# A change to a kernel

A Trainium2 kernel in raw Bass. Each change is traced through the code before it is run; then its result is given, and at the end why.

## The inputs

From the reference program:

~~~python
kernel_name = 'mk_gps_d1_gnn_r8_c3a2b9'
~~~

The reference program's inputs, by name, type and shape:

~~~text
x: float32 [384, 1024]
src: int32 [6144]
dst: int32 [6144]
edge_type_5: int32 [6144]
L0_gnn_edge_type_weights: float32 [4]
L0_gnn_wq: float32 [1024, 1024]
L0_gnn_bq: float32 [1024]
L0_gnn_wk: float32 [1024, 1024]
L0_gnn_bk: float32 [1024]
L0_gnn_wv: float32 [1024, 1024]
L0_gnn_bv: float32 [1024]
L0_gnn_wiq: float32 [1024, 1024]
L0_gnn_biq: float32 [1024]
L0_gnn_wik: float32 [1024, 1024]
L0_gnn_bik: float32 [1024]
L0_gnn_wiv: float32 [1024, 1024]
L0_gnn_biv: float32 [1024]
L0_gnn_wo: float32 [1024, 1024]
L0_gnn_bo: float32 [1024]
L0_mix_Wq: float32 [1024, 1024]
L0_mix_Wk: float32 [1024, 1024]
L0_mix_Wv: float32 [1024, 1024]
L0_mix_Wo: float32 [1024, 1024]
L0_mix_Wf: float32 [256, 64]
L0_ffn_Wr: float32 [1024, 8]
L0_ffn_br: float32 [8]
L0_ffn_W1: float32 [8, 1024, 2048]
L0_ffn_b1: float32 [8, 2048]
L0_ffn_W2: float32 [8, 2048, 1024]
L0_ffn_b2: float32 [8, 1024]
~~~

## The kernel

This version passes the check below. Parts that the changes do not touch are left out, as marked.

~~~python
from contextlib import ExitStack
import concourse.bass as bass
from concourse import mybir
F32 = mybir.dt.float32
F32R = mybir.dt.float32r
BF16 = mybir.dt.bfloat16
I32 = mybir.dt.int32
U32 = mybir.dt.uint32
ALU = mybir.AluOpType
ACT = mybir.ActivationFunctionType
AX = mybir.AxisListType
P = 128
N = 384
NT = N // P
DM = 1024
KT = DM // P
H = 16
HD = DM // H
FD = 256
E = 6144
EB = 3
ET = E // P // EB
NE = 8
DF = 2048
FT = DF // P
C = 144
ROUNDS = -(-N // C)
EPS = 1e-5
NEG = -1e30
SCALE = HD ** -0.5
PIECE = KT * P
UNIT = 2 * PIECE
RAW = 4
TURN = 2 * RAW
SPLIT = 4
AHEAD = 3
BANKS = 4
TURNS = 11
LAYER_PIECES = TURNS * TURN
PROJ_PIECES = 9 * TURN
F_TURNS = 2 * FT * KT * P // PIECE // TURN
F_PIECES = F_TURNS * TURN
F_GROUPS = FT + KT
COMBINE_STEPS = 9
EDGE_STEPS = 26
F_BANKS = 12
def build(nc, x, edges, etw, bias, wall, wf, wr, br, wffn, bffn, yrows, out):
    with ExitStack() as ctx:
        def sb(name, shape, dt=F32):
            return ctx.enter_context(nc.sbuf_tensor(name, shape, dt))
        def sem(name):
            return ctx.enter_context(nc.semaphore(name))
        bank = [ctx.enter_context(nc.psum_tensor(f"bank{i}", [P, 512], F32)) for i in range(2 * BANKS)]
        raw = sb("raw", [P, RAW, UNIT])
        whi = sb("whi", [P, SPLIT, PIECE], F32R)
        wlo = sb("wlo", [P, SPLIT, PIECE], F32R)
        x_tok = sb("x_tok", [P, NT, DM])
        a_hi = sb("a_hi", [P, KT * N], F32R)
        a_lo = sb("a_lo", [P, KT * N], F32R)
        t_hi = sb("t_hi", [P, KT * N], F32R)
        t_lo = sb("t_lo", [P, KT * N], F32R)
        dense = sb("dense", [P, 3 * KT, N])
        v_tok = sb("v_tok", [P, NT, H, HD + 1])
        mo = sb("mo", [P, NT * DM])
        mask8 = sb("mask8", [P, NT, N])
        xg = sb("xg", [P, KT, 2, C], F32R)
        pick = sb("pick", [P, NT, C], F32R)
        ident = sb("ident", [P, P])
        later = sb("later", [P, P])
        later16 = sb("later16", [P, P], BF16)
# ... lines 71 to 77 left out
        bcur = sb("bcur", [P, F_GROUPS])
# ... lines 79 to 84 left out
        sel16 = sb("sel16", [P, NT, NE], BF16)
        posi = sb("posi", [P, 2, NT], I32)
        over = sb("over", [P, 1], I32)
        A_hi, A_lo = (a[:, :].rearrange("p (k n) -> p k n", k=KT) for a in (a_hi, a_lo))
        T_hi, T_lo = (a[:, :].rearrange("p (k n) -> p k n", k=KT) for a in (t_hi, t_lo))
        X_hi, X_lo = (a[:, :].rearrange("p (t d) -> p t d", t=NT) for a in (a_hi, a_lo))
        h_hi, h_lo = (a[:, 0:FT * C].rearrange("p (k c) -> p k c", k=FT) for a in (t_hi, t_lo))
        mo_t = mo[:, :].rearrange("p (t d) -> p t d", t=NT)
        dflat = dense[:, :, :].rearrange("p k n -> p (k n)")
        free_d = dflat[:, 2 * KT * N:3 * KT * N]
# ... lines 95 to 110 left out
        zero16 = mo[:, 2832:2832 + N // 2].bitcast(BF16)
        diag = mo[:, 2 * NT * N:2 * NT * N + P]
        kv = [sb(f"kv{i}", [P, 2, HD + 1]) for i in range(2)]
        h_raw = dflat[:, 0:4 * C].rearrange("p (b c) -> p b c", b=4)
        yT = dflat[:, 1024:1024 + KT * C].rearrange("p (k c) -> p k c", k=KT)
        pick_a = dflat[:, 2304:2304 + NT * C].rearrange("p (t c) -> p t c", t=NT)
        y_main = dflat[:, 3072:4096]
        y_rest = dflat[:, 4096:5120]
        yg = [dflat[:, 5120:6144], dflat[:, 6144:7168], dflat[:, 7168:8192],
              dflat[:, 8192:9216], dflat[:, 0:1024], dflat[:, 1024:2048]]
        in_x = sem("in_x")
        in_small = sem("in_small")
        in_edges = sem("in_edges")
        raw_in = [sem(f"raw_in{i}") for i in range(RAW)]
        consts = sem("consts")
        hi_done = sem("hi_done")
        lo_done = sem("lo_done")
        used = sem("used")
# ... lines 129 to 136 left out
        gp_full = sem("gp_full")
# ... lines 138 to 165 left out
        av_done = sem("av_done")
        x2T_ready = sem("x2T_ready")
        xl_ready = sem("xl_ready")
        xl_hi = sem("xl_hi")
        xlT_ready = sem("xlT_ready")
        logits = sem("logits")
        cent = sem("cent")
# ... lines 173 to 176 left out
        b_ready = sem("b_ready")
        pick_ready = sem("pick_ready")
        pick_steps = sem("pick_steps")
        h_split = sem("h_split")
        f_full = sem("f_full")
        f_free = sem("f_free")
        f_evicted = sem("f_evicted")
        hraw_free = sem("hraw_free")
        y_in = sem("y_in")
        y_all = sem("y_all")
        rows_ready = sem("rows_ready")
# ... lines 188 to 203 left out
        gp = {(name, i): n for n, (name, i, _) in enumerate(gp_order)}
        gp_by = [e.split("+")[-1] for _, _, e in gp_order]
        def gp_bank(name, i):
            return bank[BANKS + gp[name, i] % BANKS]
        def gp_take(eng, name, i):
            n = gp[name, i] - BANKS
            if n >= 0:
                eng.wait_ge(gp_act if gp_by[n] == "act" else gp_dve, gp_by[:n + 1].count(gp_by[n]))
        def gp_wait(eng, name, i):
            eng.wait_ge(gp_full, gp[name, i] + 1)
        def halves(k):
            return raw[:, (k // 2) % RAW, (k % 2) * PIECE:(k % 2 + 1) * PIECE]
        def feature(h, i):
            b = gp_bank("feat", 4 * h + i)
            if i < 2:
                return qf[h % 2][:, i, :], b[:, 0:N]
            if i == 2:
                return kf[h % 2][:, 0:2, :], b[:, :].rearrange("p (t f) -> p t f", t=2)
            return kf[h % 2][:, 2, :], b[:, 0:FD]
        block = ctx.enter_context(nc.Block())
        @block.sync
        def _(sp):
            for t in range(NT):
                sp.dma_start(x_tok[:, t, :], x[t]).then_inc(in_x, 16)
            for dst, src in ((biases[:, :], bias), (wr_sb[:, :, :], wr), (br_sb[:, :], br), (etw_sb[:, :], etw),
                             (wf_sb[0:HD, :], wf), (wf_sb[HD:P, :], wf), (bffn_sb[:, :, :], bffn)):
                sp.dma_start(dst, src).then_inc(in_small, 16)
            with sp.Fori(0, TURNS) as turn:
                for s in range(RAW):
                    sp.wait_ge(lo_done, turn * TURN + 2 * s + 2)
                    sp.dma_start(raw[:, s, :], wall[bass.ds(turn * RAW + s, 1)].rearrange("a p n -> (a p) n")).then_inc(raw_in[s], 16)
            def expert(g, e):
                for q in range(F_TURNS):
                    for s in range(RAW):
                        sp.wait_ge(lo_done, g * F_PIECES + LAYER_PIECES + q * TURN + 2 * s + 2)
                        sp.dma_start(raw[:, s, :], wffn[bass.ds(e * (F_TURNS * RAW) + q * RAW + s, 1)].rearrange("a p n -> (a p) n")).then_inc(raw_in[s], 16)
            with sp.Fori(0, NE) as g:
                expert(g, g)
            sp.wait_ge(routed, 1)
            more = sp.value_load(over[0:1, 0:1])
            with sp.If(more > 0):
                with sp.Fori(1, ROUNDS) as r:
                    with sp.Fori(0, NE) as e:
                        expert(r * NE + e, e)
                sp.wait_ge(fin, NT * ROUNDS)
            for t in range(NT):
                sp.wait_ge(fin, t + 1)
                sp.dma_start(out[t], x_tok[:, t, :]).then_inc(stored, 16)
            sp.wait_ge(stored, 16 * NT)
        @block.gpsimd
        def _(pool):
            pool.memset(ident[:, :], 0.0).then_inc(consts, 1)
            pool.memset(later[:, :], 1.0).then_inc(consts, 1)
            pool.memset(ones16[:, :], 1.0).then_inc(consts, 1)
# ... lines 258 to 279 left out
            pool.dma_start(ecol_i, edges).then_inc(in_edges, 16)
            def expert(g, e):
                pool.wait_ge(f_evicted, g * F_GROUPS + BANKS)
                pool.tensor_copy(bcur[:, :], bffn_sb[:, bass.ds(e, 1), :].rearrange("p a g -> p (a g)")).then_inc(b_ready, 1)
            def fetch(r):
                pool.wait_ge(y_all, r + 1)
                pool.wait_ge(rows_ready, r + 1)
                pool.sem_inc(fetching, 1)
                for t in range(NT):
                    for c in range(2):
                        pool.indirect_dma_start(out=yg[2 * t + c], out_offset=None, in_=yrows,
                                                in_offset=bass.IndirectOffsetOnAxis(ap=posi[:, c, t:t + 1].bitcast(U32), axis=0)).then_inc(got[2 * t + c], 16)
            pool.wait_ge(in_small, 16 * 7)
            pool.wait_ge(routed, 1)
            with pool.Fori(0, NE) as g:
                expert(g, g)
            more = pool.value_load(over[0:1, 0:1])
# ... lines 297 to 303 left out
        def _(act):
            seq = [0]
            def link(ins):
                seq[0] += 1
                ins.then_inc(act_seq, 1)
                act.wait_ge(act_seq, seq[0])
            act.sem_inc(f_evicted, BANKS)
            def hi(turn, k, first):
                if k % 2 == 0:
                    act.wait_ge(raw_in[(k // 2) % RAW], (turn + k // TURN + 1) * 16)
                act.wait_ge(used, first + k + 1)
                act.activation(whi[:, k % SPLIT, :], halves(k), ACT.Copy).then_inc(hi_done, 1)
            act.wait_ge(var_ready, 1)
            act.activation(small[:, 8:8 + NT], small[:, 4:4 + NT], ACT.Sqrt).then_inc(std_ready, 1)
            for k in range(AHEAD):
                hi(0, k, 0)
            for i in range(KT):
                gp_wait(act, "xnT", i)
                act.activation(A_hi[:, i, :], gp_bank("xnT", i)[:, 0:N], ACT.Copy).then_inc(hi_copy, 1)
            with act.Fori(0, EB) as m:
                for j in range(TURN):
# ... lines 325 to 363 left out
            for h in range(H + 2):
# ... lines 365 to 370 left out
                if 1 <= h <= H:
# ... lines 372 to 374 left out
                    elif g == 0:
                        act.wait_ge(gp_full, gp["moT", KT - 1] + 1)
                    for t in range(NT):
                        gp_wait(act, "probT", NT * g + t)
                        act.activation(probT[g % 2][:, t, :], gp_bank("probT", NT * g + t)[:, 0:N], ACT.Copy).then_inc(gp_act, 1)
                if h >= 2 and h % 2 == 1:
                    c = (h - 2) // 2
                    act.wait_ge(av_full, 2 * c + 2)
                    act.activation(T_hi[:, c, :], bank[c % 2][:, 0:N], ACT.Copy).then_inc(av_hi, 1)
            for i in range(2 * TURN - AHEAD):
                hi(9, i + AHEAD, PROJ_PIECES)
            act.wait_ge(var_ready, 2)
            act.activation(small[:, 8:8 + NT], small[:, 4:4 + NT], ACT.Sqrt).then_inc(std_ready, 1)
            act.wait_ge(xl_ready, 1)
            for i in range(KT):
                gp_wait(act, "xlT", i)
                act.activation(dense[:, i, :], gp_bank("xlT", i)[:, 0:N], ACT.Copy).then_inc(gp_act, 1)
            act.activation(a_hi[:, :], mo[:, :], ACT.Copy).then_inc(xl_hi, 1)
            act.wait_ge(cent, 1)
            act.activation(rt[:, 1], rt[:, 0], ACT.Exp).then_inc(rexp, 1)
            def expert(g, e):
                turn0 = g * F_TURNS + TURNS
                first = g * F_PIECES + LAYER_PIECES
                for k in range(AHEAD):
                    hi_f(turn0, k, first)
                for i in range(KT):
                    act.wait_ge(f_full, g * F_BANKS + i + 1 + BANKS)
                    act.activation(xg[:, i, :, :], bank[BANKS + i % BANKS][:, 0:2 * C].rearrange("p (a c) -> p a c", a=2),
                                   ACT.Copy).then_inc(f_free, 1)
                act.wait_ge(b_ready, g + 1)
                for i in range(FT):
                    act.wait_ge(used, first + i + 1 + SPLIT)
                    act.wait_ge(hraw_free, g * FT + i + 1)
                    act.activation(h_raw[:, i % 4, :], bank[i % BANKS][:, 0:C], ACT.Relu,
                                   bias=bcur[:, i:i + 1]).then_inc(f_evicted, 1)
                    hi_f(turn0, i + AHEAD, first)
                for i in range(KT):
                    act.wait_ge(used, first + FT + 2 * i + 2 + SPLIT)
                    act.activation(yT[:, i, :], bank[i % BANKS][:, 0:C], ACT.Identity,
                                   bias=bcur[:, FT + i:FT + i + 1]).then_inc(f_evicted, 1)
                    for k in range(FT + 2 * i + AHEAD, FT + 2 * i + AHEAD + 2):
                        if k < F_PIECES:
                            hi_f(turn0, k, first)
                act.wait_ge(y_in, g * 32 + 32)
                for i in range(2):
                    act.wait_ge(f_full, g * F_BANKS + KT + 1 + i + BANKS)
                    act.activation(y_main[:, i * 512:(i + 1) * 512], bank[BANKS + i][:, :], ACT.Copy).then_inc(f_free, 1)
                for i in range(2):
                    act.wait_ge(f_full, g * F_BANKS + KT + 3 + i + BANKS)
                    act.activation(y_rest[0:C - P, i * 512:(i + 1) * 512], bank[BANKS + 2 + i][0:C - P, :], ACT.Copy).then_inc(f_free, 1)
                act.wait_ge(f_free, g * F_BANKS + F_BANKS + BANKS)
                act.dma_start(yrows[bass.ds(e * C, P), :], y_main).then_inc(y_in, 16)
                act.dma_start(yrows[bass.ds(e * C + P, C - P), :], y_rest[0:C - P, :]).then_inc(y_in, 16)
            def hi_f(turn0, k, first):
                if k % 2 == 0:
                    act.wait_ge(raw_in[(k // 2) % RAW], (turn0 + k // TURN + 1) * 16)
                act.wait_ge(used, first + k + 1)
                act.activation(whi[:, k % SPLIT, :], halves(k), ACT.Copy).then_inc(hi_done, 1)
            act.sem_inc(f_free, BANKS)
            act.sem_inc(y_in, 32)
            with act.Fori(0, NE) as g:
                expert(g, g)
            act.wait_ge(y_in, NE * 32 + 32)
            act.sem_inc(y_all, 1)
# ... lines 439 to 448 left out
        def _(pe):
            def piece(k, dst, rhs_hi, rhs_lo, start, stop, n=KT):
                w_hi = whi[:, k % SPLIT, :].rearrange("p (c o) -> p c o", c=n)
                w_lo = wlo[:, k % SPLIT, :].rearrange("p (c o) -> p c o", c=n)
                for c in range(n):
                    pe.matmul(dst, w_hi[:, c, :], rhs_hi[:, c, :], start=(start and c == 0), stop=False)
                    pe.matmul(dst, w_hi[:, c, :], rhs_lo[:, c, :], start=False, stop=False)
                    last = pe.matmul(dst, w_lo[:, c, :], rhs_hi[:, c, :], start=False, stop=(stop and c == n - 1))
                return last
# ... lines 458 to 597 left out
            for i in range(KT):
                gp_take(pe, "xlT", i)
                for t in range(NT):
                    last = pe.transpose(gp_bank("xlT", i)[:, t * P:(t + 1) * P], mo_t[:, t, i * P:(i + 1) * P], ident[:, :])
                last.then_inc(gp_full, 1)
            gp_take(pe, "logit", 0)
            pe.wait_ge(gp_act, gp_by[:gp["xlT", KT - 1] + 1].count("act"))
            for t in range(NT):
                for i in range(KT):
                    last = pe.matmul(gp_bank("logit", 0)[:, t * NE:(t + 1) * NE], dense[:, i, t * P:(t + 1) * P], wr_sb[:, i, :],
                                     start=(i == 0), stop=(i == KT - 1))
            last.then_inc(gp_full, 1)
            gp_take(pe, "rank", 0)
            pe.wait_ge(sel_ready, 1)
            for t in range(NT + 1):
                for s in range(min(t + 1, NT)):
                    last = pe.matmul(gp_bank("rank", 0)[:, t * NE:(t + 1) * NE], (later16 if s == t else ones16)[:, :], sel16[:, s, :],
                                     start=(s == 0), stop=(s == min(t, NT - 1)))
            last.then_inc(gp_full, 1)
            pe.wait_ge(xl_hi, 2)
            pe.wait_ge(gp_dve, gp_by.count("dve"))
            def expert(g, e):
                first = g * F_PIECES + LAYER_PIECES
                pe.wait_ge(pick_ready, g + 1)
                for i in range(KT):
                    pe.wait_ge(f_free, g * F_BANKS + i + 1)
                    for a, src in enumerate((X_hi, X_lo)):
                        for t in range(NT):
                            last = pe.matmul(bank[BANKS + i % BANKS][:, a * C:(a + 1) * C], src[:, t, i * P:(i + 1) * P],
                                             pick[:, t, :], start=(t == 0), stop=(t == NT - 1))
                    last.then_inc(f_full, 1)
                pe.wait_ge(f_free, g * F_BANKS + KT + BANKS)
                for i in range(FT):
                    pe.wait_ge(lo_done, first + i + 1 + TURN)
                    pe.wait_ge(f_evicted, g * F_GROUPS + i + 1)
                    piece(i, bank[i % BANKS][:, 0:C], xg[:, :, 0, :], xg[:, :, 1, :], True, True).then_inc(used, 1)
                pe.wait_ge(hraw_free, g * FT + FT + BANKS)
                for i in range(KT):
                    pe.wait_ge(f_evicted, g * F_GROUPS + FT + i + 1)
                    for a in range(2):
                        k = FT + 2 * i + a
                        pe.wait_ge(lo_done, first + k + 1 + TURN)
                        piece(k, bank[i % BANKS][:, 0:C], h_hi[:, a * KT:(a + 1) * KT, :], h_lo[:, a * KT:(a + 1) * KT, :],
                              a == 0, a == 1).then_inc(used, 1)
                for part, cols in enumerate((slice(0, P), slice(P, C))):
                    rows = cols.stop - cols.start
                    for i in range(2):
                        n = KT + 2 * part + i
                        pe.wait_ge(f_evicted, g * F_GROUPS + FT + 4 * i + 4 + BANKS)
                        pe.wait_ge(f_free, g * F_BANKS + n + 1)
                        for c in range(4):
                            last = pe.transpose(bank[BANKS + n % BANKS][0:rows, c * P:(c + 1) * P], yT[:, 4 * i + c, cols], ident[:, :])
                        last.then_inc(f_full, 1)
            pe.sem_inc(f_full, BANKS)
            with pe.Fori(0, NE) as g:
                expert(g, g)
            pe.wait_ge(routed, 1)
# ... lines 655 to 660 left out
        def _(dve):
            seq = [0]
            def link(ins):
                seq[0] += 1
                ins.then_inc(dve_seq, 1)
                dve.wait_ge(dve_seq, seq[0])
            dve.sem_inc(lo_done, TURN)
            dve.sem_inc(evicted, BANKS)
            dve.sem_inc(hraw_free, BANKS)
            def lo(k, first):
                dve.wait_ge(hi_done, first + k + 1)
                dve.tensor_tensor(wlo[:, k % SPLIT, :], halves(k), whi[:, k % SPLIT, :].bitcast(F32), ALU.subtract).then_inc(lo_done, 1)
            def normalize(n):
                mv = small[:, 12:12 + 2 * NT].rearrange("p (t a) -> p t a", a=2)
# ... lines 675 to 683 left out
                link(last)
                dve.tensor_scalar(small[:, 4:4 + NT], mv[:, :, 1], EPS, None, ALU.add).then_inc(var_ready, 1)
                dve.wait_ge(std_ready, n + 1)
                r = small[:, 0:NT]
# ... lines 688 to 715 left out
                def step(ins):
                    steps[0] += 1
                    ins.then_inc(edup_done, 1)
                    dve.wait_ge(edup_done, m * EDGE_STEPS + steps[0])
# ... lines 720 to 823 left out
            for h in range(H + 3):
# ... lines 825 to 845 left out
                if h >= 3 and h % 2 == 1:
                    c = (h - 3) // 2
                    dve.wait_ge(av_hi, c + 1)
                    dve.tensor_tensor(T_lo[:, c, :], bank[c % 2][:, 0:N], T_hi[:, c, :].bitcast(F32), ALU.subtract).then_inc(av_done, 1)
            for i in range(KT):
                dve.wait_ge(used, PROJ_PIECES + 2 * i + 2 + SPLIT)
                dve.tensor_scalar(dense[:, i, :], bank[i % BANKS][:, 0:N], biases[:, 6 * KT + i:6 * KT + i + 1], None, ALU.add)\
                   .then_inc(evicted, 1)
                for k in range(2 * i + AHEAD, 2 * i + AHEAD + 2):
                    if k < 2 * TURN:
                        lo(k, PROJ_PIECES)
            for i in range(2 * NT):
                gp_wait(dve, "x2", i)
                r = x_tok[:, i // 2, (i % 2) * 512:(i % 2 + 1) * 512]
                dve.tensor_tensor(r, gp_bank("x2", i)[:, :], r, ALU.add).then_inc(gp_dve, 1)
            dve.wait_ge(gp_dve, gp_by[:gp["x2", 2 * NT - 1] + 1].count("dve"))
            normalize(1)
            gp_wait(dve, "logit", 0)
            lg = gp_bank("logit", 0)[:, 0:NT * NE].rearrange("p (t e) -> p t e", t=NT)
            cen, ex, prb, srt, sel0, sel1, pos, tm = (rt[:, i] for i in range(8))
            mx = small[:, 52:52 + NT].rearrange("p (t a) -> p t a", a=1)
            brb = br_sb[:, :].rearrange("p (a e) -> p a e", a=1).to_broadcast([P, NT, NE])
            dve.tensor_tensor(cen, lg, brb, ALU.add).then_inc(gp_dve, 1)
            dve.wait_ge(gp_dve, gp_by[:gp["logit", 0] + 1].count("dve"))
            link(dve.tensor_reduce(mx, cen, AX.X, ALU.max))
            dve.tensor_tensor(cen, cen, mx.to_broadcast([P, NT, NE]), ALU.subtract).then_inc(cent, 1)
            dve.wait_ge(rexp, 1)
            link(dve.tensor_reduce(mx, ex, AX.X, ALU.add))
# ... lines 874 to 897 left out
            cnt = small[:, 62:63]
            dve.tensor_reduce(cnt, gp_bank("rank", 0)[:, NT * NE:(NT + 1) * NE], AX.X, ALU.max).then_inc(gp_dve, 1)
            dve.wait_ge(gp_dve, gp_by.count("dve"))
            dve.tensor_scalar(over[:, :], cnt, float(C), None, ALU.is_gt).then_inc(routed, 1)
            dve.wait_ge(xl_hi, 1)
            dve.tensor_tensor(a_lo[:, :], mo[:, :], a_hi[:, :].bitcast(F32), ALU.subtract).then_inc(xl_hi, 1)
            def expert(g, e):
                first = g * F_PIECES + LAYER_PIECES
                dve.wait_ge(f_full, g * F_BANKS + BANKS)
                for t in range(NT):
                    dve.tensor_scalar(pick_a[:, t, :], slot_iota[:, :], small[:, 56 + t:57 + t], None, ALU.is_equal).then_inc(pick_steps, 1)
                dve.wait_ge(pick_steps, g * (NT + 1) + NT)
                for t in range(NT):
                    last = dve.scalar_tensor_tensor(out=pick[:, t, :], in0=slot_iota[:, :], scalar=small[:, 59 + t:60 + t],
                                                    in1=pick_a[:, t, :], op0=ALU.is_equal, op1=ALU.add)
                last.then_inc(pick_ready, 1)
                dve.wait_ge(pick_ready, g + 1)
                dve.tensor_scalar(slot_iota[:, :], slot_iota[:, :], float(C), None, ALU.add).then_inc(pick_steps, 1)
                for k in range(AHEAD):
                    lo(k, first)
                for i in range(FT):
                    dve.wait_ge(f_evicted, g * F_GROUPS + i + 1 + BANKS)
                    if i == 0:
                        dve.wait_ge(used, first + SPLIT)
                    dve.tensor_copy(h_hi[:, i, :], h_raw[:, i % 4, :]).then_inc(h_split, 1)
                    dve.wait_ge(h_split, g * FT + i + 1)
                    dve.tensor_tensor(h_lo[:, i, :], h_raw[:, i % 4, :], h_hi[:, i, :].bitcast(F32), ALU.subtract).then_inc(hraw_free, 1)
                    lo(i + AHEAD, first)
                for k in range(FT + AHEAD, F_PIECES):
                    lo(k, first)
                dve.wait_ge(pick_steps, (g + 1) * (NT + 1))
            round_pos = small[:, 136:136 + 2 * NT]
            below = small[:, 142:142 + 2 * NT]
            here = small[:, 148:148 + 2 * NT]
            weight = small[:, 154:154 + 2 * NT]
            def combine(r):
                steps = [0]
                def step(ins):
                    steps[0] += 1
                    ins.then_inc(combine_steps, 1)
                    dve.wait_ge(combine_steps, r * COMBINE_STEPS + steps[0])
                step(dve.tensor_scalar(below, round_pos, float(NE * C), None, ALU.is_lt))
                step(dve.tensor_scalar(here, round_pos, 0.0, None, ALU.is_ge))
                step(dve.tensor_tensor(here, here, below, ALU.mult))
                step(dve.tensor_tensor(below, round_pos, here, ALU.mult))
                dve.tensor_copy(posi[:, :, :], below.rearrange("p (c t) -> p c t", c=2)).then_inc(rows_ready, 1)
                step(dve.tensor_tensor(weight.rearrange("p (c t) -> p c t", c=2), here.rearrange("p (c t) -> p c t", c=2),
                                       rt[:, 3, :, 0:2].rearrange("p t c -> p c t"), ALU.mult))
                step(dve.tensor_scalar(round_pos, round_pos, float(-NE * C), None, ALU.add))
                for t in range(NT):
                    for c in range(2):
                        dve.wait_ge(got[2 * t + c], 16 * r + 16)
                        ins = dve.scalar_tensor_tensor(out=x_tok[:, t, :], in0=yg[2 * t + c], scalar=weight[:, c * NT + t:c * NT + t + 1],
                                                       in1=x_tok[:, t, :], op0=ALU.mult, op1=ALU.add)
                        if c == 0:
                            step(ins)
                    ins.then_inc(fin, 1)
                dve.wait_ge(fin, NT * r + NT)
                assert steps[0] == COMBINE_STEPS, steps[0]
            with dve.Fori(0, NE) as g:
                expert(g, g)
            combine(0)
            more = dve.value_load(over[0:1, 0:1])
# ... lines 961 to 965 left out
def kernel(**inputs):
# ... lines 967 to 969 left out
    a = {k: np.asarray(v) for k, v in inputs.items()}
    def pieces(w):
        return w.reshape(KT, P, KT, P).transpose(0, 3, 2, 1).reshape(KT, P, PIECE)
    def units(p):
        return p.reshape(-1, 2, P, PIECE).transpose(0, 2, 1, 3).reshape(-1, P, UNIT)
    def columns(v):
        return v.reshape(-1, P).T
    g = {k[7:]: v for k, v in a.items() if k.startswith("L0_gnn_")}
    first = [a["L0_mix_Wq"], a["L0_mix_Wk"], a["L0_mix_Wv"], g["wq"], g["wiq"], g["wk"], g["wik"], g["wv"], g["wiv"]]
    last = np.stack([pieces(a["L0_mix_Wo"]), pieces(g["wo"])], axis=1).reshape(2 * KT, P, PIECE)
# ... lines 980 to 982 left out
    wffn = units(np.concatenate([w1, w2], axis=1).reshape(-1, P, PIECE))
# ... lines 984 to 998 left out
    aps = {k[3:]: nc.dram_tensor(k, v.shape, mybir.dt.from_np(v.dtype), kind="ExternalInput").ap() for k, v in arrays.items()}
    yrows = nc.dram_tensor("yrows", (NE * C, DM), F32, kind="Internal").ap()
    out = nc.dram_tensor("out", (NT, P, DM), F32, kind="ExternalOutput").ap()
# ... lines 1002 to 1005 left out
~~~

## The check

Each version is built for the chip and then run in the instruction-level simulator with its race detector on. The run must end, and the outputs must be finite and agree with the reference within bounds. A version can fail by a data race, a semaphore race, a deadlock, NaN or inf, wrong values, a read of memory that it has not written, or a refusal by the build. The simulator fills memory that was never written with NaN and refuses most reads of bytes that still belong to an earlier tile.

## Change 1, to the kernel above

~~~diff
--- before.py
+++ after.py
@@ -43,7 +43,11 @@
 F_GROUPS = FT + KT
 COMBINE_STEPS = 9
 EDGE_STEPS = 26
-F_BANKS = 12
+GK = 3
+G_BANKS = -(-KT // GK)
+Y_BANKS = 4
+Y_BANK = (3, 0, 1, 2)
+PRE = 2
 def build(nc, x, edges, etw, bias, wall, wf, wr, br, wffn, bffn, yrows, out):
     with ExitStack() as ctx:
         def sb(name, shape, dt=F32):
@@ -55,16 +59,14 @@
         whi = sb("whi", [P, SPLIT, PIECE], F32R)
         wlo = sb("wlo", [P, SPLIT, PIECE], F32R)
         x_tok = sb("x_tok", [P, NT, DM])
-        a_hi = sb("a_hi", [P, KT * N], F32R)
-        a_lo = sb("a_lo", [P, KT * N], F32R)
-        t_hi = sb("t_hi", [P, KT * N], F32R)
-        t_lo = sb("t_lo", [P, KT * N], F32R)
+        a_all = sb("a_all", [P, 2 * KT * N], F32R)
+        t_all = sb("t_all", [P, 2 * KT * N], F32R)
         dense = sb("dense", [P, 3 * KT, N])
         v_tok = sb("v_tok", [P, NT, H, HD + 1])
         mo = sb("mo", [P, NT * DM])
         mask8 = sb("mask8", [P, NT, N])
         xg = sb("xg", [P, KT, 2, C], F32R)
-        pick = sb("pick", [P, NT, C], F32R)
+        pick = sb("pick", [P, NT, C], BF16)
         ident = sb("ident", [P, P])
         later = sb("later", [P, P])
         later16 = sb("later16", [P, P], BF16)
@@ -85,10 +87,9 @@
         sel16 = sb("sel16", [P, NT, NE], BF16)
         posi = sb("posi", [P, 2, NT], I32)
         over = sb("over", [P, 1], I32)
-        A_hi, A_lo = (a[:, :].rearrange("p (k n) -> p k n", k=KT) for a in (a_hi, a_lo))
-        T_hi, T_lo = (a[:, :].rearrange("p (k n) -> p k n", k=KT) for a in (t_hi, t_lo))
-        X_hi, X_lo = (a[:, :].rearrange("p (t d) -> p t d", t=NT) for a in (a_hi, a_lo))
-        h_hi, h_lo = (a[:, 0:FT * C].rearrange("p (k c) -> p k c", k=FT) for a in (t_hi, t_lo))
+        A_hi, A_lo = (a_all[:, i * KT * N:(i + 1) * KT * N].rearrange("p (k n) -> p k n", k=KT) for i in range(2))
+        T_hi, T_lo = (t_all[:, i * KT * N:(i + 1) * KT * N].rearrange("p (k n) -> p k n", k=KT) for i in range(2))
+        hid = t_all[:, 0:FT * 2 * C].rearrange("p (k a c) -> p k a c", k=FT, a=2)
         mo_t = mo[:, :].rearrange("p (t d) -> p t d", t=NT)
         dflat = dense[:, :, :].rearrange("p k n -> p (k n)")
         free_d = dflat[:, 2 * KT * N:3 * KT * N]
@@ -111,13 +112,16 @@
         zero16 = mo[:, 2832:2832 + N // 2].bitcast(BF16)
         diag = mo[:, 2 * NT * N:2 * NT * N + P]
         kv = [sb(f"kv{i}", [P, 2, HD + 1]) for i in range(2)]
+        x_rest = dflat[:, 0:NT * DM]
+        x16 = [dflat[:, 4608 + i * NT * DM // 2:4608 + (i + 1) * NT * DM // 2].bitcast(BF16) for i in range(3)]
+        X16 = [a.rearrange("p (t d) -> p t d", t=NT) for a in x16]
         h_raw = dflat[:, 0:4 * C].rearrange("p (b c) -> p b c", b=4)
-        yT = dflat[:, 1024:1024 + KT * C].rearrange("p (k c) -> p k c", k=KT)
-        pick_a = dflat[:, 2304:2304 + NT * C].rearrange("p (t c) -> p t c", t=NT)
-        y_main = dflat[:, 3072:4096]
-        y_rest = dflat[:, 4096:5120]
-        yg = [dflat[:, 5120:6144], dflat[:, 6144:7168], dflat[:, 7168:8192],
-              dflat[:, 8192:9216], dflat[:, 0:1024], dflat[:, 1024:2048]]
+        left = dflat[:, 4 * C:8 * C].rearrange("p (b c) -> p b c", b=4)
+        yT = dflat[:, 8 * C:(8 + KT) * C].rearrange("p (k c) -> p k c", k=KT)
+        y_main = dflat[:, 2304:3328]
+        y_rest = dflat[:, 3328:4352]
+        pick_a = mask8[:, :, 0:C]
+        yg = [m[:, i * DM:(i + 1) * DM] for m in (mo, dflat) for i in range(3)]
         in_x = sem("in_x")
         in_small = sem("in_small")
         in_edges = sem("in_edges")
@@ -166,7 +170,8 @@
         av_done = sem("av_done")
         x2T_ready = sem("x2T_ready")
         xl_ready = sem("xl_ready")
-        xl_hi = sem("xl_hi")
+        x16_ready = sem("x16_ready")
+        x16_rest = sem("x16_rest")
         xlT_ready = sem("xlT_ready")
         logits = sem("logits")
         cent = sem("cent")
@@ -177,11 +182,15 @@
         b_ready = sem("b_ready")
         pick_ready = sem("pick_ready")
         pick_steps = sem("pick_steps")
-        h_split = sem("h_split")
-        f_full = sem("f_full")
-        f_free = sem("f_free")
+        g_full = sem("g_full")
+        g_hi = sem("g_hi")
+        g_done = sem("g_done")
+        y_full = sem("y_full")
+        y_free = sem("y_free")
+        f_left = sem("f_left")
         f_evicted = sem("f_evicted")
-        hraw_free = sem("hraw_free")
+        h_hi = sem("h_hi")
+        h_done = sem("h_done")
         y_in = sem("y_in")
         y_all = sem("y_all")
         rows_ready = sem("rows_ready")
@@ -232,19 +241,27 @@
                 for s in range(RAW):
                     sp.wait_ge(lo_done, turn * TURN + 2 * s + 2)
                     sp.dma_start(raw[:, s, :], wall[bass.ds(turn * RAW + s, 1)].rearrange("a p n -> (a p) n")).then_inc(raw_in[s], 16)
-            def expert(g, e):
-                for q in range(F_TURNS):
-                    for s in range(RAW):
-                        sp.wait_ge(lo_done, g * F_PIECES + LAYER_PIECES + q * TURN + 2 * s + 2)
-                        sp.dma_start(raw[:, s, :], wffn[bass.ds(e * (F_TURNS * RAW) + q * RAW + s, 1)].rearrange("a p n -> (a p) n")).then_inc(raw_in[s], 16)
-            with sp.Fori(0, NE) as g:
-                expert(g, g)
+            def unit(g, u, e):
+                sp.wait_ge(lo_done, g * F_PIECES + LAYER_PIECES + 2 * u + 2)
+                sp.dma_start(raw[:, u % RAW, :], wffn[bass.ds(e * (F_TURNS * RAW) + u, 1)].rearrange("a p n -> (a p) n"))\
+                  .then_inc(raw_in[u % RAW], 16)
+            def expert(g, e, e_next):
+                for u in range(PRE, F_TURNS * RAW):
+                    unit(g, u, e)
+                for u in range(PRE):
+                    unit(g + 1, u, e_next)
+            for u in range(PRE):
+                unit(0, u, 0)
+            with sp.Fori(0, NE - 1) as g:
+                expert(g, g, g + 1)
+            expert(NE - 1, NE - 1, 0)
             sp.wait_ge(routed, 1)
             more = sp.value_load(over[0:1, 0:1])
             with sp.If(more > 0):
                 with sp.Fori(1, ROUNDS) as r:
-                    with sp.Fori(0, NE) as e:
-                        expert(r * NE + e, e)
+                    with sp.Fori(0, NE - 1) as e:
+                        expert(r * NE + e, e, e + 1)
+                    expert(r * NE + (NE - 1), NE - 1, 0)
                 sp.wait_ge(fin, NT * ROUNDS)
             for t in range(NT):
                 sp.wait_ge(fin, t + 1)
@@ -290,6 +307,11 @@
                         pool.indirect_dma_start(out=yg[2 * t + c], out_offset=None, in_=yrows,
                                                 in_offset=bass.IndirectOffsetOnAxis(ap=posi[:, c, t:t + 1].bitcast(U32), axis=0)).then_inc(got[2 * t + c], 16)
             pool.wait_ge(in_small, 16 * 7)
+            pool.wait_ge(x16_ready, 1)
+            pool.wait_ge(gp_full, gp["logit", 0] + 1)
+            pool.tensor_tensor(x_rest, mo[:, :], x16[0], ALU.subtract).then_inc(x16_rest, 1)
+            pool.wait_ge(x16_ready, 2)
+            pool.tensor_tensor(x16[2], x_rest, x16[1], ALU.subtract).then_inc(x16_rest, 1)
             pool.wait_ge(routed, 1)
             with pool.Fori(0, NE) as g:
                 expert(g, g)
@@ -307,7 +329,6 @@
                 seq[0] += 1
                 ins.then_inc(act_seq, 1)
                 act.wait_ge(act_seq, seq[0])
-            act.sem_inc(f_evicted, BANKS)
             def hi(turn, k, first):
                 if k % 2 == 0:
                     act.wait_ge(raw_in[(k // 2) % RAW], (turn + k // TURN + 1) * 16)
@@ -381,7 +402,7 @@
                     c = (h - 2) // 2
                     act.wait_ge(av_full, 2 * c + 2)
                     act.activation(T_hi[:, c, :], bank[c % 2][:, 0:N], ACT.Copy).then_inc(av_hi, 1)
-            for i in range(2 * TURN - AHEAD):
+            for i in range(2 * TURN):
                 hi(9, i + AHEAD, PROJ_PIECES)
             act.wait_ge(var_ready, 2)
             act.activation(small[:, 8:8 + NT], small[:, 4:4 + NT], ACT.Sqrt).then_inc(std_ready, 1)
@@ -389,49 +410,55 @@
             for i in range(KT):
                 gp_wait(act, "xlT", i)
                 act.activation(dense[:, i, :], gp_bank("xlT", i)[:, 0:N], ACT.Copy).then_inc(gp_act, 1)
-            act.activation(a_hi[:, :], mo[:, :], ACT.Copy).then_inc(xl_hi, 1)
+            act.activation(x16[0], mo[:, :], ACT.Copy).then_inc(x16_ready, 1)
             act.wait_ge(cent, 1)
             act.activation(rt[:, 1], rt[:, 0], ACT.Exp).then_inc(rexp, 1)
+            act.wait_ge(x16_rest, 1)
+            act.activation(x16[1], x_rest, ACT.Copy).then_inc(x16_ready, 1)
+            def hi_f(g, k):
+                if k % 2 == 0:
+                    act.wait_ge(raw_in[(k // 2) % RAW], (g * F_TURNS + (TURNS + k // TURN + 1)) * 16)
+                act.wait_ge(used, g * F_PIECES + LAYER_PIECES + k + 1)
+                act.activation(whi[:, k % SPLIT, :], halves(k), ACT.Copy).then_inc(hi_done, 1)
+            def gathered(g):
+                for j in range(G_BANKS):
+                    ks = min(GK, KT - j * GK)
+                    act.wait_ge(g_full, g * G_BANKS + j + 1)
+                    act.activation(xg[:, j * GK:j * GK + ks, 0, :], bank[BANKS + j][:, 0:ks * C].rearrange("p (k c) -> p k c", k=ks),
+                                   ACT.Copy).then_inc(g_hi, 1)
+            def group(g, i, pieces):
+                act.wait_ge(used, g * F_PIECES + LAYER_PIECES + pieces + SPLIT)
+                act.wait_ge(f_evicted, g * F_GROUPS + i + 1)
+                act.activation(left[:, i % 4, :], bank[i % BANKS][:, 0:C], ACT.Identity, bias=bcur[:, i:i + 1]).then_inc(f_left, 1)
+            def hidden(g, i):
+                act.wait_ge(f_evicted, g * F_GROUPS + i + 1 + BANKS)
+                act.activation(hid[:, i, 0, :], h_raw[:, i % 4, :], ACT.Relu).then_inc(h_hi, 1)
             def expert(g, e):
-                turn0 = g * F_TURNS + TURNS
-                first = g * F_PIECES + LAYER_PIECES
-                for k in range(AHEAD):
-                    hi_f(turn0, k, first)
-                for i in range(KT):
-                    act.wait_ge(f_full, g * F_BANKS + i + 1 + BANKS)
-                    act.activation(xg[:, i, :, :], bank[BANKS + i % BANKS][:, 0:2 * C].rearrange("p (a c) -> p a c", a=2),
-                                   ACT.Copy).then_inc(f_free, 1)
                 act.wait_ge(b_ready, g + 1)
                 for i in range(FT):
-                    act.wait_ge(used, first + i + 1 + SPLIT)
-                    act.wait_ge(hraw_free, g * FT + i + 1)
-                    act.activation(h_raw[:, i % 4, :], bank[i % BANKS][:, 0:C], ACT.Relu,
-                                   bias=bcur[:, i:i + 1]).then_inc(f_evicted, 1)
-                    hi_f(turn0, i + AHEAD, first)
+                    hi_f(g, i + AHEAD)
+                    group(g, i, i + 1)
+                    if i >= 1:
+                        hidden(g, i - 1)
+                hidden(g, FT - 1)
                 for i in range(KT):
-                    act.wait_ge(used, first + FT + 2 * i + 2 + SPLIT)
-                    act.activation(yT[:, i, :], bank[i % BANKS][:, 0:C], ACT.Identity,
-                                   bias=bcur[:, FT + i:FT + i + 1]).then_inc(f_evicted, 1)
-                    for k in range(FT + 2 * i + AHEAD, FT + 2 * i + AHEAD + 2):
-                        if k < F_PIECES:
-                            hi_f(turn0, k, first)
+                    for k in range(2):
+                        hi_f(g, FT + 2 * i + k + AHEAD)
+                    group(g, FT + i, FT + 2 * i + 2)
+                gathered(g + 1)
                 act.wait_ge(y_in, g * 32 + 32)
                 for i in range(2):
-                    act.wait_ge(f_full, g * F_BANKS + KT + 1 + i + BANKS)
-                    act.activation(y_main[:, i * 512:(i + 1) * 512], bank[BANKS + i][:, :], ACT.Copy).then_inc(f_free, 1)
+                    act.wait_ge(y_full, g * Y_BANKS + i + 1 + Y_BANKS)
+                    act.activation(y_main[:, i * 512:(i + 1) * 512], bank[BANKS + Y_BANK[i]][:, :], ACT.Copy).then_inc(y_free, 1)
                 for i in range(2):
-                    act.wait_ge(f_full, g * F_BANKS + KT + 3 + i + BANKS)
-                    act.activation(y_rest[0:C - P, i * 512:(i + 1) * 512], bank[BANKS + 2 + i][0:C - P, :], ACT.Copy).then_inc(f_free, 1)
-                act.wait_ge(f_free, g * F_BANKS + F_BANKS + BANKS)
+                    act.wait_ge(y_full, g * Y_BANKS + i + 3 + Y_BANKS)
+                    act.activation(y_rest[0:C - P, i * 512:(i + 1) * 512], bank[BANKS + Y_BANK[2 + i]][0:C - P, :], ACT.Copy).then_inc(y_free, 1)
+                act.wait_ge(y_free, g * Y_BANKS + Y_BANKS + Y_BANKS)
                 act.dma_start(yrows[bass.ds(e * C, P), :], y_main).then_inc(y_in, 16)
                 act.dma_start(yrows[bass.ds(e * C + P, C - P), :], y_rest[0:C - P, :]).then_inc(y_in, 16)
-            def hi_f(turn0, k, first):
-                if k % 2 == 0:
-                    act.wait_ge(raw_in[(k // 2) % RAW], (turn0 + k // TURN + 1) * 16)
-                act.wait_ge(used, first + k + 1)
-                act.activation(whi[:, k % SPLIT, :], halves(k), ACT.Copy).then_inc(hi_done, 1)
-            act.sem_inc(f_free, BANKS)
+            act.sem_inc(y_free, Y_BANKS)
             act.sem_inc(y_in, 32)
+            gathered(0)
             with act.Fori(0, NE) as g:
                 expert(g, g)
             act.wait_ge(y_in, NE * 32 + 32)
@@ -614,41 +641,57 @@
                     last = pe.matmul(gp_bank("rank", 0)[:, t * NE:(t + 1) * NE], (later16 if s == t else ones16)[:, :], sel16[:, s, :],
                                      start=(s == 0), stop=(s == min(t, NT - 1)))
             last.then_inc(gp_full, 1)
-            pe.wait_ge(xl_hi, 2)
+            pe.wait_ge(x16_rest, 2)
             pe.wait_ge(gp_dve, gp_by.count("dve"))
+            def gather(g):
+                pe.wait_ge(pick_ready, g + 1)
+                for j in range(G_BANKS):
+                    pe.wait_ge(y_free, g * Y_BANKS + Y_BANK.index(j) + 1)
+                    for k in range(j * GK, min(KT, (j + 1) * GK)):
+                        o = bank[BANKS + j][:, (k - j * GK) * C:(k - j * GK + 1) * C]
+                        for a in range(3):
+                            for t in range(NT):
+                                last = pe.matmul(o, X16[a][:, t, k * P:(k + 1) * P], pick[:, t, :],
+                                                 start=(a == 0 and t == 0), stop=(a == 2 and t == NT - 1))
+                    last.then_inc(g_full, 1)
+            def piece_f(k, dst, rhs, start, stop):
+                w_hi = whi[:, k % SPLIT, :].rearrange("p (c o) -> p c o", c=KT)
+                w_lo = wlo[:, k % SPLIT, :].rearrange("p (c o) -> p c o", c=KT)
+                for c in range(KT):
+                    pe.matmul(dst, w_hi[:, c, :], rhs[:, c, :], start=(start and c == 0), stop=False)
+                    last = pe.matmul(dst, w_lo[:, c, :], rhs[:, c, :], start=False, stop=(stop and c == KT - 1))
+                return last
             def expert(g, e):
                 first = g * F_PIECES + LAYER_PIECES
-                pe.wait_ge(pick_ready, g + 1)
-                for i in range(KT):
-                    pe.wait_ge(f_free, g * F_BANKS + i + 1)
-                    for a, src in enumerate((X_hi, X_lo)):
-                        for t in range(NT):
-                            last = pe.matmul(bank[BANKS + i % BANKS][:, a * C:(a + 1) * C], src[:, t, i * P:(i + 1) * P],
-                                             pick[:, t, :], start=(t == 0), stop=(t == NT - 1))
-                    last.then_inc(f_full, 1)
-                pe.wait_ge(f_free, g * F_BANKS + KT + BANKS)
+                pe.wait_ge(g_done, (g + 1) * G_BANKS)
                 for i in range(FT):
                     pe.wait_ge(lo_done, first + i + 1 + TURN)
                     pe.wait_ge(f_evicted, g * F_GROUPS + i + 1)
-                    piece(i, bank[i % BANKS][:, 0:C], xg[:, :, 0, :], xg[:, :, 1, :], True, True).then_inc(used, 1)
-                pe.wait_ge(hraw_free, g * FT + FT + BANKS)
+                    piece_f(i, bank[i % BANKS][:, 0:2 * C], xg[:, :, :, :].rearrange("p k a c -> p k (a c)"), True, True).then_inc(used, 1)
                 for i in range(KT):
                     pe.wait_ge(f_evicted, g * F_GROUPS + FT + i + 1)
                     for a in range(2):
                         k = FT + 2 * i + a
                         pe.wait_ge(lo_done, first + k + 1 + TURN)
-                        piece(k, bank[i % BANKS][:, 0:C], h_hi[:, a * KT:(a + 1) * KT, :], h_lo[:, a * KT:(a + 1) * KT, :],
-                              a == 0, a == 1).then_inc(used, 1)
-                for part, cols in enumerate((slice(0, P), slice(P, C))):
+                        if i == 0:
+                            pe.wait_ge(h_done, g * FT + (a + 1) * KT + BANKS)
+                        piece_f(k, bank[i % BANKS][:, 0:2 * C], hid[:, a * KT:(a + 1) * KT, :, :].rearrange("p k a c -> p k (a c)"),
+                                a == 0, a == 1).then_inc(used, 1)
+                gather(g + 1)
+                for n in range(Y_BANKS):
+                    part, i = divmod(n, 2)
+                    cols = (slice(0, P), slice(P, C))[part]
                     rows = cols.stop - cols.start
-                    for i in range(2):
-                        n = KT + 2 * part + i
-                        pe.wait_ge(f_evicted, g * F_GROUPS + FT + 4 * i + 4 + BANKS)
-                        pe.wait_ge(f_free, g * F_BANKS + n + 1)
-                        for c in range(4):
-                            last = pe.transpose(bank[BANKS + n % BANKS][0:rows, c * P:(c + 1) * P], yT[:, 4 * i + c, cols], ident[:, :])
-                        last.then_inc(f_full, 1)
-            pe.sem_inc(f_full, BANKS)
+                    pe.wait_ge(f_evicted, g * F_GROUPS + FT + 4 * i + 4 + BANKS)
+                    if n == 0:
+                        pe.wait_ge(y_free, g * Y_BANKS + 1)
+                    else:
+                        pe.wait_ge(g_done, (g + 1) * G_BANKS + Y_BANK[n] + 1)
+                    for c in range(4):
+                        last = pe.transpose(bank[BANKS + Y_BANK[n]][0:rows, c * P:(c + 1) * P], yT[:, 4 * i + c, cols], ident[:, :])
+                    last.then_inc(y_full, 1)
+            pe.sem_inc(y_full, Y_BANKS)
+            gather(0)
             with pe.Fori(0, NE) as g:
                 expert(g, g)
             pe.wait_ge(routed, 1)
@@ -666,7 +709,8 @@
                 dve.wait_ge(dve_seq, seq[0])
             dve.sem_inc(lo_done, TURN)
             dve.sem_inc(evicted, BANKS)
-            dve.sem_inc(hraw_free, BANKS)
+            dve.sem_inc(f_evicted, BANKS)
+            dve.sem_inc(h_done, BANKS)
             def lo(k, first):
                 dve.wait_ge(hi_done, first + k + 1)
                 dve.tensor_tensor(wlo[:, k % SPLIT, :], halves(k), whi[:, k % SPLIT, :].bitcast(F32), ALU.subtract).then_inc(lo_done, 1)
@@ -852,8 +896,7 @@
                 dve.tensor_scalar(dense[:, i, :], bank[i % BANKS][:, 0:N], biases[:, 6 * KT + i:6 * KT + i + 1], None, ALU.add)\
                    .then_inc(evicted, 1)
                 for k in range(2 * i + AHEAD, 2 * i + AHEAD + 2):
-                    if k < 2 * TURN:
-                        lo(k, PROJ_PIECES)
+                    lo(k, PROJ_PIECES)
             for i in range(2 * NT):
                 gp_wait(dve, "x2", i)
                 r = x_tok[:, i // 2, (i % 2) * 512:(i % 2 + 1) * 512]
@@ -899,11 +942,7 @@
             dve.tensor_reduce(cnt, gp_bank("rank", 0)[:, NT * NE:(NT + 1) * NE], AX.X, ALU.max).then_inc(gp_dve, 1)
             dve.wait_ge(gp_dve, gp_by.count("dve"))
             dve.tensor_scalar(over[:, :], cnt, float(C), None, ALU.is_gt).then_inc(routed, 1)
-            dve.wait_ge(xl_hi, 1)
-            dve.tensor_tensor(a_lo[:, :], mo[:, :], a_hi[:, :].bitcast(F32), ALU.subtract).then_inc(xl_hi, 1)
-            def expert(g, e):
-                first = g * F_PIECES + LAYER_PIECES
-                dve.wait_ge(f_full, g * F_BANKS + BANKS)
+            def choose(g):
                 for t in range(NT):
                     dve.tensor_scalar(pick_a[:, t, :], slot_iota[:, :], small[:, 56 + t:57 + t], None, ALU.is_equal).then_inc(pick_steps, 1)
                 dve.wait_ge(pick_steps, g * (NT + 1) + NT)
@@ -913,19 +952,38 @@
                 last.then_inc(pick_ready, 1)
                 dve.wait_ge(pick_ready, g + 1)
                 dve.tensor_scalar(slot_iota[:, :], slot_iota[:, :], float(C), None, ALU.add).then_inc(pick_steps, 1)
-                for k in range(AHEAD):
-                    lo(k, first)
+                dve.wait_ge(pick_steps, (g + 1) * (NT + 1))
+            def gathered(g):
+                for j in range(G_BANKS):
+                    ks = min(GK, KT - j * GK)
+                    dve.wait_ge(g_hi, g * G_BANKS + j + 1)
+                    dve.tensor_tensor(xg[:, j * GK:j * GK + ks, 1, :], bank[BANKS + j][:, 0:ks * C].rearrange("p (k c) -> p k c", k=ks),
+                                      xg[:, j * GK:j * GK + ks, 0, :].bitcast(F32), ALU.subtract).then_inc(g_done, 1)
+            def group(g, i, dst):
+                dve.wait_ge(f_left, g * F_GROUPS + i + 1)
+                dve.tensor_tensor(dst, bank[i % BANKS][:, C:2 * C], left[:, i % 4, :], ALU.add).then_inc(f_evicted, 1)
+            def h_low(g, i):
+                dve.wait_ge(h_hi, g * FT + i + 1)
+                dve.scalar_tensor_tensor(out=hid[:, i, 1, :], in0=h_raw[:, i % 4, :], scalar=0.0, in1=hid[:, i, 0, :].bitcast(F32),
+                                         op0=ALU.max, op1=ALU.subtract).then_inc(h_done, 1)
+            def expert(g, e):
+                first = g * F_PIECES + LAYER_PIECES
                 for i in range(FT):
-                    dve.wait_ge(f_evicted, g * F_GROUPS + i + 1 + BANKS)
+                    dve.wait_ge(h_done, g * FT + i + 1)
+                    group(g, i, h_raw[:, i % 4, :])
+                    if i >= 1:
+                        h_low(g, i - 1)
+                    lo(i + AHEAD, first)
+                h_low(g, FT - 1)
+                for i in range(KT):
+                    if i == 1:
+                        choose(g + 1)
                     if i == 0:
-                        dve.wait_ge(used, first + SPLIT)
-                    dve.tensor_copy(h_hi[:, i, :], h_raw[:, i % 4, :]).then_inc(h_split, 1)
-                    dve.wait_ge(h_split, g * FT + i + 1)
-                    dve.tensor_tensor(h_lo[:, i, :], h_raw[:, i % 4, :], h_hi[:, i, :].bitcast(F32), ALU.subtract).then_inc(hraw_free, 1)
-                    lo(i + AHEAD, first)
-                for k in range(FT + AHEAD, F_PIECES):
-                    lo(k, first)
-                dve.wait_ge(pick_steps, (g + 1) * (NT + 1))
+                        dve.wait_ge(y_full, g * Y_BANKS + Y_BANKS)
+                    group(g, FT + i, yT[:, i, :])
+                    for k in range(2):
+                        lo(FT + 2 * i + k + AHEAD, first)
+                gathered(g + 1)
             round_pos = small[:, 136:136 + 2 * NT]
             below = small[:, 142:142 + 2 * NT]
             here = small[:, 148:148 + 2 * NT]
@@ -954,6 +1012,8 @@
                     ins.then_inc(fin, 1)
                 dve.wait_ge(fin, NT * r + NT)
                 assert steps[0] == COMBINE_STEPS, steps[0]
+            choose(0)
+            gathered(0)
             with dve.Fori(0, NE) as g:
                 expert(g, g)
             combine(0)
~~~

### Trace

1. The diff in order.
 - Constants: F_BANKS goes. GK=3, G_BANKS=ceil(8/3)=3, Y_BANKS=4, Y_BANK=(3,0,1,2) and PRE=2 come in.
 - Buffers: a_hi/a_lo and t_hi/t_lo merge into a_all/t_all at the same total size. pick becomes bf16. x_rest, x16, left, yT, y_main and y_rest are laid out in dense; pick_a moves to mask8, yg to mo and dense.
 - Semaphores: xl_hi, h_split, f_full, f_free and hraw_free go. x16_ready, x16_rest, g_full, g_hi, g_done, y_full, y_free, f_left, h_hi and h_done come in.
 - SP: units are prefetched two ahead into the next expert.
 - Pool: two subtracts form x_rest and x16[2].
 - ACT: the projection loop splits three pieces further. New functions gathered, group and hidden; y copies count y_free.
 - PE: new gather and piece_f; expert g ends with gather(g + 1), then the transposes.
 - DVE: f_evicted and h_done are seeded with BANKS; choose, gathered, group and h_low replace the old body.

2. Layout of dense (9216 floats per partition). x_rest is 0..3072. Each x16 takes 1536 floats: 4608..6144, 6144..7680, 7680..9216, so the last ends exactly at the tensor's end. h_raw is 0..576, left 576..1152, yT 1152..2304, y_main 2304..3328, y_rest 3328..4352. None of the per-expert buffers touches x16. hid needs 16*288=4608 floats of the 6144 in t_all. All fit.

3. Does the Pool overwrite dense 0..3072 while logit matmuls still read it? `pool.wait_ge(gp_full, gp["logit", 0] + 1)` comes first, and that increment is on the last logit matmul. The ACT write of x16[0] is covered by x16_ready 1. ACT reads x_rest after x16_rest 1, and PE starts gather after x16_rest 2. The operands are all in SBUF, as GpSimd requires. The order closes.

4. Projection prefetch. ACT now runs k up to 18 in `hi(9, i + AHEAD, PROJ_PIECES)`. Pieces 16..18 need raw_in of slots 0 and 1 at (9+2+1)*16=192. SP's `unit(0, 0, 0)` and `unit(0, 1, 0)` wait lo_done 88+2=90 and 92; with the seed 8 those are 82 and 84 pieces, both reached in the projection. k=18 needs used 72+19=91, the seed 4 plus 87 pieces, which PE supplies without the experts. DVE's last trip, i=7, does lo(17) and lo(18). This closes.

5. First gather. DVE runs choose(0) and gives pick_ready 1. In gather(0) the waits are y_free `0*4 + Y_BANK.index(j) + 1`: for j=0,1,2 the index is 1,2,3, so the values are 2, 3, 4. ACT's `act.sem_inc(y_free, Y_BANKS)` gives 4, and all pass. Three banks take 3, 3, 2 blocks of 144 columns, at most 432 of 512 fp32. ACT gathered(0) waits g_full 1,2,3; DVE gathered(0) waits g_hi 1,2,3 and makes g_done 3. PE expert 0 waits `(g + 1) * G_BANKS`=3. It starts.

6. First expert, hidden groups. PE writes 288 columns into bank i%4 after f_evicted i+1 (seed 4). ACT copies columns 0:C into left and signals f_left; DVE waits f_left before it reads C:2C of the same bank, so those two readers are serialized, as the Trainium skill's PSUM page demands of two engines on one bank and quadrant. DVE's group i=4 waits h_done 5, so h_low(0) has finished with h_raw slot 0, after h_hi 1. Middle trip i=8: PE waits f_evicted 9, seed 4 plus groups 0..4, which frees bank 0. Last, i=15: h_done reaches 4+16=20, and PE's a=1 waits 0+16+4=20. The eight output groups wait f_evicted 17..24 and proceed.

7. DVE meanwhile in expert 0: at output i=0 `dve.wait_ge(y_full, g * Y_BANKS + Y_BANKS)` is 4, met by PE's seed of 4. At i=1 choose(1) rewrites pick; gathered(0) on DVE had waited on g_hi 3 and so on g_full 3, so gather(0) has read the old pick. pick_ready becomes 2. No fault here.

8. Does gather(1) get its banks? After the output pieces PE calls `gather(g + 1)`, with argument 1 at g=0. `pe.wait_ge(pick_ready, g + 1)` needs 2 and passes. Then `pe.wait_ge(y_free, g * Y_BANKS + Y_BANK.index(j) + 1)` for j=0 needs 1*4+1+1=6.

9. Who can raise y_free to 6? The name is new, so its increments are only in added lines: the seed of 4, and four activations per expert marked `.then_inc(y_free, 1)`. No expert has copied y yet, so the value is 4. The fifth increment is ACT's y_main copy in expert 0, behind `act.wait_ge(y_full, g * Y_BANKS + i + 1 + Y_BANKS)`, which is 5. y_full is 4 from PE's seed; its fifth increment rides on the transposes in PE's expert 0, which stand after gather(1) in PE's stream.

10. A second link leads the same way: ACT calls `gathered(g + 1)` before those copies and waits g_full 1*3+0+1=4, while gather(0) left it at 3. The fourth increment belongs to gather(1), the very call that is blocked. So PE waits on y_free 6, ACT on g_full 4, and DVE in gathered(1) on g_hi 4.

11. Could the count be meant differently? The transpose for n=0 waits `y_free, g * Y_BANKS + 1`, which with the seed of 4 means copy 0 of expert g-1. To release banks 4..6 from expert g-1 inside gather(g+1), the needed totals are 4g+2, 4g+3, 4g+4; the code asks for 4g+6, 4g+7, 4g+8. It asks for copies from expert g, issued only after the gather. The first call passes only because its argument is 0. For every later argument the totals are four too high, so the block is independent of timing.

12. Remaining places. The transposes for n=1..3 wait g_done `(g + 1) * G_BANKS + Y_BANK[n] + 1`=4,5,6, which is consistent with gather before transposes. The later-round lines of ACT, PE and DVE are left out, so left and yg reuse there is not judged. No operand in the diff looks illegal: the DVE subtract takes one PSUM input, and group takes one PSUM and one SBUF input.

13. Weighing. Steps 2 to 7 found nothing before expert 0's output pieces finish. Step 9 gives a closed cycle PE → ACT → PE at the first gather(1), on every schedule. The forecast is a hang in the first expert.

Verdict before the run: it deadlocks (chance of passing: 3 in 100).

### Result

The version deadlocked.

~~~text
DeadlockException: Deadlock detected!
simulate(): machine quiescent with 42 timeline(s) still parked — deadlock:
  core 0 I-1850: parked on SemWait { wait: SyncWait { sync_type: semaphore, id: 163, ant_name: Some("g_full"), wait_mode: sem_ge_reg, wait_value: None, wait_reg: Some("Activation_tmp_1847") }, receive_overhead_ns: 8 }
  core 0 I-5316: parked on SemWait { wait: SyncWait { sync_type: semaphore, id: 167, ant_name: Some("y_free"), wait_mode: sem_ge_reg, wait_value: None, wait_reg: Some("PE_tmp_5313") }, receive_overhead_ns: 29 }
~~~

## Trying a fix

Steps 8 to 11 found this. `I-5316` is PE in `gather(1)`, waiting for `y_free` 6 against 4; `I-1850` is ACT waiting for `g_full` 4 against 3. A repair can ask for expert g-1's copies, passing `gather` that base separately from its own index.

~~~diff
--- before.py
+++ after.py
@@ -644,8 +644,8 @@
             pe.wait_ge(x16_rest, 2)
             pe.wait_ge(gp_dve, gp_by.count("dve"))
-            def gather(g):
+            def gather(g, freed):
                 pe.wait_ge(pick_ready, g + 1)
                 for j in range(G_BANKS):
-                    pe.wait_ge(y_free, g * Y_BANKS + Y_BANK.index(j) + 1)
+                    pe.wait_ge(y_free, freed + Y_BANK.index(j) + 1)
                     for k in range(j * GK, min(KT, (j + 1) * GK)):
                         o = bank[BANKS + j][:, (k - j * GK) * C:(k - j * GK + 1) * C]
@@ -678,5 +678,5 @@
                         piece_f(k, bank[i % BANKS][:, 0:2 * C], hid[:, a * KT:(a + 1) * KT, :, :].rearrange("p k a c -> p k (a c)"),
                                 a == 0, a == 1).then_inc(used, 1)
-                gather(g + 1)
+                gather(g + 1, g * Y_BANKS)
                 for n in range(Y_BANKS):
                     part, i = divmod(n, 2)
@@ -692,5 +692,5 @@
                     last.then_inc(y_full, 1)
             pe.sem_inc(y_full, Y_BANKS)
-            gather(0)
+            gather(0, 0)
             with pe.Fori(0, NE) as g:
                 expert(g, g)
~~~

`gather(1)` now asks for 2, 3 and 4, which the seed gives; in expert g, from g = 1 on, the totals 4g+2 to 4g+4 still cover the last reads of its banks. Then `g_full`, `g_hi`, `g_done`, the transposes and the copies follow in order. The first gather keeps its counts. The handover between experts and the combine run for the first time, so a race over reused `dense` or `mo`, or wrong values, could still show. Chance of passing: 86 in 100.

The patched version passed the check.

The run confirms that the new base ends the cycle and that no second fault shows in the simulator; the patched version was not run on a chip. This cures the fault: from `gather(2)` on, `freed` still makes each gather wait for the copies that last read its banks, and before `gather(1)` PE's `g_done` wait at the head of expert 0 has already covered those reads, so no release is skipped, no order is added and the gather stays ahead of the transposes. Whether the overflow rounds ran is not shown.

## Why change 1 failed

The rule comes from the code: a wait is met only by increments that can run before it passes, so a bank-release wait may count only copies that do not themselves depend on the waiting work.

Before the change, PE gathered for expert g at the head of expert g. The wait `pe.wait_ge(f_free, g * F_BANKS + i + 1)` counted evictions that ACT issued for work already ahead of it in PE's stream, so the expert's own index was the right base.

A chip would hang too (not run): the Trainium skill's page on debugging hangs lists an unsatisfiable set of semaphore waits as a usual cause.

The trace in hindsight. The forecast was right. Steps 8 and 9 decided it, and step 10 named the ACT wait that is also printed. Step 11's "four too high" holds, and the patched version lowers the base by that four. In step 4, "the seed 4" of `used` rests on a line left out; the later-round lines that step 12 set aside are left out too. The result settles the cycle at the first `gather(1)`. The patched version settles, for the simulator, that the layout, prefetch and hidden-group waits, which it leaves as they were, are accepted on the path that the check ran.

To carry over. When a change moves the next iteration's work ahead of the current iteration's evictions, recompute each bank-release wait with the next index (here g = 1, not 0) and check that the seed plus the increments that do not depend on the waiting work reach the threshold.
